# Two-layer network: modulated causal attention, mixture of experts, recurrent scan, feed-forward

A Trainium2 kernel in raw Bass, and a series of changes to it. Each change is traced through the code, then its result is given.

The kernel handles 16 sequences of 256 tokens as 8 chunks of 512, first through attention and a layer of eight routed experts plus a shared one, then through a recurrent scan and a feed-forward layer. `schedule` builds one list, `P.steps`, and the engine functions issue their share of each stage in the order of that list, with `weave` interleaving attention stages of neighbouring batches. `Ring` hands out PSUM banks and SBUF slots and records the signal that ends the slot's previous use, and the next user waits on it through `prior`. Each signal except `store` is a semaphore raised once per step, `at` turns a step into the count to wait for, and `Waits` omits a wait whose count that engine has already waited for. Values for matmuls are often split into a high part and a low remainder, kept in separate tiles.

## The inputs

The reference program's inputs, by name, type and shape:

~~~text
L0_attn_x: float32 [16, 256, 128]
L0_attn_w_q: float32 [128, 128]
L0_attn_w_k: float32 [128, 32]
L0_attn_w_v: float32 [128, 32]
L0_attn_w_o: float32 [128, 128]
L0_attn_norm_w: float32 [128]
L0_ffn_gate_w: float32 [128, 8]
L0_ffn_bias: float32 [8]
L0_ffn_up_w: float32 [8, 128, 512]
L0_ffn_up_b: float32 [8, 512]
L0_ffn_down_w: float32 [8, 512, 128]
L0_ffn_down_b: float32 [8, 128]
L0_ffn_sw_up: float32 [128, 512]
L0_ffn_sb_up: float32 [512]
L0_ffn_sw_down: float32 [512, 128]
L0_ffn_sb_down: float32 [128]
L0_c: float32 [16, 128]
L0_wmod: float32 [128, 768]
L1_attn_w_ln_z: float32 [128, 128]
L1_attn_b_ln_z: float32 [128]
L1_attn_w_dt: float32 [128, 128]
L1_attn_b_dt: float32 [128]
L1_attn_w_y: float32 [128, 128]
L1_attn_b_y: float32 [128]
L1_attn_w_yact: float32 [128, 128]
L1_attn_b_yact: float32 [128]
L1_attn_h0: float32 [128]
L1_attn_w_fc: float32 [512, 128]
L1_attn_b_fc: float32 [512]
L1_attn_w_fcact: float32 [512, 128]
L1_attn_b_fcact: float32 [512]
L1_attn_w_out: float32 [128, 512]
L1_attn_b_out: float32 [128]
L1_attn_g_sio: float32 [128]
L1_attn_g_ffn: float32 [128]
L1_ffn_W_r: float32 [128, 128]
L1_ffn_W_k: float32 [128, 128]
L1_ffn_W_v: float32 [128, 128]
L1_ffn_mu_r: float32 [128]
L1_ffn_mu_k: float32 [128]
L1_c: float32 [16, 128]
L1_wmod: float32 [128, 768]
~~~

## The kernel

This version passes the check below. Parts that the changes do not touch are left out, as marked.

~~~python
from contextlib import ExitStack
import numpy as np
import concourse.bass as bass
from concourse import mybir
F = mybir.dt.float32
R = mybir.dt.float32r
B16 = mybir.dt.bfloat16
ALU = mybir.AluOpType
ACT = mybir.ActivationFunctionType
AX = mybir.AxisListType
NB, S, D = 16, 256, 128
T = NB * S
CH = 512
NCH = T // CH
E, FF = 8, 512
NEG = -1.0e38
LAG, NG = 5, 7
C_ID, C_MEAN, C_RF, C_L, C_QM, C_KM, C_BM, C_ON, C_EPS = 0, 128, 256, 512, 576, 577, 578, 582, 586
NCONST = 590
def constants():
    c = np.zeros((128, NCONST), np.float32)
    c[:, C_ID:C_ID + 128] = np.eye(128)
# ... lines 23 to 45 left out
    m[:, 128:640] = np.tile(np.where(q[None, :] > q[:, None], NEG, 0.0), (1, 4))
    m[:, 640:1152] = np.tile(np.where(q[None, :] < q[:, None], NEG, 0.0), (1, 4))
    return c, m, sel
class Ring:
    def __init__(self, ids, ends=None):
        self.ids, self.n = list(ids), 0
        self.ends = dict(ends or {})
    def take(self, end):
        k = self.ids[self.n % len(self.ids)]
        self.n += 1
        prior, self.ends[k] = self.ends.get(k, ()), (end,)
        return k, prior
class Plan:
    def __init__(self):
        self.steps, self.count, self.nth, self.slot, self.prior = [], {}, {}, {}, {}
    def put(self, stage, *key):
        self.count[stage] = self.nth[(stage, *key)] = self.count.get(stage, 0) + 1
        self.steps.append((stage, *key))
    def take(self, ring, what, *key, end):
        self.slot[(what, *key)], self.prior[(what, *key)] = ring.take(end)
def pipeline(gens, depth):
    gens, live = list(gens), []
    while gens or live:
        if gens and len(live) < depth:
            live.append(gens.pop(0))
        for g in list(live):
            if next(g, 1) == 1:
                live.remove(g)
def weave(pairs):
    live = [[g, k, 0] for g, k in pairs]
    total = max(k for _, k, _ in live)
    for i in range(total):
        for x in live:
            while x[0] is not None and x[2] * total <= i * x[1]:
                x[2] += 1
                if next(x[0], 1) == 1:
                    x[0] = None
    for x in live:
        if x[0] is not None:
            for _ in x[0]:
                pass
SIGNALS = {
    "sg_exp": "silu", "silu": "silu", "silu_tp": "silu_t", "silu_T": "silu_t", "mod_mm": "modmm", "mod_cp": "modmm",
    "mod": "modmm", "vec_tp": "vecs", "vec": "vecs", "vec2": "vecs", "sel": "vecs", "x_tp": "load", "x_in": "load",
    "mean": "ln_mean", "xc": "ln_mean", "sq": "ln_sq", "var": "ln_var", "rs": "ln_rs", "normed": "ln_norm", "h": "ln_mod",
    "rsq": "rms_sq", "rvar": "rms_var", "rrs": "rms_rs", "xn": "rms_norm",
    "wq": "wq", "pj_mm": "pj", "pj_tt": "pj", "pj_th": "pj", "low": "pj_low", "v_mm": "pj_v", "va": "pj_v",
    "kz_d": "spread", "kz_p": "spread", "mx_mm": "mx", "mx_red": "mx", "mh": "mh", "qm_tp": "qm", "qm": "qm",
    "at_mm": "at", "at_exp": "at", "pv": "pv", "ot": "ot", "ot_tp": "nrm", "sn": "nrm", "st_tp": "st", "st": "st",
    "wo_mm": "wo", "wo_h": "wo", "att_x": "wo",
    "rt_mm": "rt_mm", "rt_lin": "rt_mm", "rt_sig": "rt_sig", "rt_sum": "rt_sum", "wst": "rt_out",
    "w_hi": "w_up", "lo_s": "w_ls", "lo_x": "w_lx",
    "hh": "split_h", "hl": "split_h", "rw_tp": "rows", "rw": "rows", "up": "up", "gelu": "up", "gh": "up", "gl_d": "up_d",
    "gl_p": "up_p", "wb_mm": "wb", "wb": "wb", "down": "down", "dn": "gather", "acc": "acc_add",
    "fin_tp": "fin0", "fin": "fin1", "fin_bk": "fin2", "moe_x": "fin3",
    "tw_tp": "tw", "tw_hi": "tw", "tw_lo": "tw_split",
    "z_mm": "rec", "z": "rec", "d_mm": "rec", "A": "rec", "Bz": "scan", "hs": "scan",
    "ya_mm": "ya", "ya": "ya", "y_mm": "y", "y": "y", "hy": "hy",
# ... lines 104 to 108 left out
def schedule():
    P = Plan()
    put, take = P.put, P.take
    R0 = Ring(range(8))
    XC, SQ, RS_ = Ring(range(6)), Ring(range(4)), Ring(range(4))
# ... lines 114 to 163 left out
    def first(c):
        take(R0, "load", c, end=("x_in", c))
        put("load", c)
        yield
        yield from layernorm(c, "a0", R0)
        yield from rmsnorm(c, "q", R0)
    pipeline([modulation()] + [first(c) for c in range(NCH)], NCH + 1)
    put("wq")
    XC, SQ, RS_ = (Ring(range(n), {k: r.ends[k] for k in range(n)}) for r, n in ((XC, 4), (SQ, 2), (RS_, 2)))
    RR = Ring([0, 1, 6], R0.ends)
    RV = Ring([7], R0.ends)
    RE = Ring([0, 1], {n: R0.ends[2 + 2 * n] + R0.ends[3 + 2 * n] for n in range(2)})
    LDT = Ring(range(2))
# ... lines 177 to 190 left out
    def maxima(b):
# ... lines 192 to 198 left out
        for h in range(2):
            take(RR, "qm", b, h, end=("qm", b, h))
            put("qm", b, h)
            yield
    def attend(b):
        for u in range(6):
            take(RE, "at", b, u, end=("at_exp", b, u))
            put("at", b, u)
            yield
    def combine(b):
        for h in range(2):
            take(RV, "pv", b, h, end=("ot", b, h))
            for j in range(4):
                put("pv", b, h, j)
                yield
            put("ot", b, h)
        for blk in range(2):
            take(RR, "nrm", b, blk, end=("sn", b, blk))
            put("nrm", b, blk)
            yield
        take(RR, "st", b, end=("st", b))
        put("st", b)
        yield
        take(RR, "wo", b, end=("wo_h", b))
        put("wo", b)
        yield
# ... lines 225 to 240 left out
    def norm_route(b):
        if b >= 3 and b % 2 == 1:
            yield from layernorm((b - 3) // 2, "f0", RR, False)
        if b >= 4 and b % 2 == 0:
            yield from route((b - 4) // 2, RR)
    projs = {}
    def stage1(b):
        if b < NB:
            if b == 0:
                projs[0] = project(0)
            if b % 2 == 0:
                yield from projs.pop(b // 2)
            put("spread", b)
            yield
            yield from maxima(b)
            if b % 2 and b + 1 < NB:
                projs[(b + 1) // 2] = p = project((b + 1) // 2)
                for _ in range(3):
                    next(p)
                    yield
    for _ in stage1(0):
        pass
    for b in range(NB + 1):
        weave([(stage1(b + 1), 20), (combine(b - 1) if b > 0 else iter(()), 12), (attend(b) if b < NB else iter(()), 6),
               (norm_route(b), 9)])
    ends = {**R0.ends, **{k: RR.ends[k] for k in (0, 1, 6)}, 7: RV.ends[7]}
    for n in range(2):
        ends[2 + 2 * n] = ends[3 + 2 * n] = RE.ends[n]
    RU, RD, RW, RS = Ring(range(4), ends), Ring(range(4, 6), ends), Ring([6], ends), Ring([7], ends)
    RAW = Ring(range(3))
    WTS, GF, GS, HS2 = Ring(range(2)), Ring(range(3)), Ring(range(NG)), Ring(range(2))
    WBS, TMPS, ACC, OUTN = (Ring(range(2)) for _ in range(4))
    order = [8] + list(range(8))
    def weights(ex):
        for kind in "ud":
            take(RAW, "raw", ex, kind, end=("lo_s" if ex == 8 else "lo_x", ex, kind))
            put("w_up", ex, kind)
            put("w_ls" if ex == 8 else "w_lx", ex, kind)
    def split_h(c):
        take(HS2, "hh", c, end=("up", c, 7, 3))
        put("split_h", c)
        yield
    def rows(c):
        take(WTS, "wts", c, end=("wb_mm", c, 7))
        take(RS, "rows", c, end=("rw", c))
        put("rows", c)
        yield
# ... lines 288 to 300 left out
    def second(c, ring, hold):
        yield from layernorm(c, "a1", ring, hold)
        if not hold:
            yield
        yield from rmsnorm(c, "g", ring, hold)
# ... lines 306 to 362 left out
    XC, SQ, RS_ = (Ring(range(n), {**r.ends, n - 1: t_moe, n - 2: t_moe}) for r, n in ((XC, 6), (SQ, 4), (RS_, 4)))
    ends = {**RU.ends, **RD.ends, **RW.ends, **RS.ends}
    R0 = Ring(range(7), ends)
    SZ, SD = (Ring(range(3), {k: t_moe for k in range(3)}) for _ in range(2))
# ... lines 367 to 374 left out
    def last():
        yield from finish(NCH - 1)
        yield from second(NCH - 1, RS, False)
# ... lines 378 to 403 left out
    def last_norm(c):
        while c not in added:
            yield
        yield from rmsnorm(c, "h", R0)
    YA, YT = SZ, SD
# ... lines 409 to 412 left out
    XH, XL = (Ring(range(2), {k: t_moe for k in range(2)}) for _ in range(2))
    scans = tuple(("hs", c) for c in range(NCH))
    HF, FA = (Ring(range(4), {k: scans for k in range(4)}) for _ in range(2))
    HH, HL = (Ring(range(8), {k: t_moe for k in range(8)}) for _ in range(2))
    def split_x(c):
        take(XH, "xh", c, end=("f_mm", c, 3))
        take(XL, "xl", c, end=("f_mm", c, 3))
        put("splx", c)
    def mlp_out(c):
        take(R0, "mo", c, end=("mo", c))
        put("mo", c)
# ... lines 424 to 439 left out
    MR, MK, UT, YO = SZ, SD, HF, FA
    KK, RA = Ring(range(2)), Ring(range(4))
# ... lines 442 to 470 left out
    def __init__(self, eng):
        self.eng, self.seen = eng, {}
    def wait_ge(self, sem, value):
        if self.seen.get(id(sem), 0) < value:
            self.eng.wait_ge(sem, value)
            self.seen[id(sem)] = value
def build(nc, i, out):
    ctx = ExitStack()
    with ctx:
        program(nc, i, out, ctx)
ROWS = [("L0_attn_norm_w", 1), ("L0_ffn_down_b", 8), ("L0_ffn_sb_down", 1), ("L0_ffn_up_b", 32),
# ... lines 482 to 485 left out
PLACE, NROW = {}, 0
# ... lines 487 to 489 left out
TURN = ((0, 2), (2, 4), (6, 1), (7, 4), (11, 4), (15, 4))
NAMES = ["L1_attn_w_ln_z", "L1_attn_w_dt", "L1_attn_w_y", "L1_attn_w_yact", "L1_ffn_W_r", "L1_ffn_W_k", "L1_ffn_W_v"]
def program(nc, i, out, ctx):
    P = schedule()
    slot, prior = P.slot, P.prior
    sems = {n: ctx.enter_context(nc.semaphore("s_" + n)) for n in SIGNALS}
    def at(signal, *key):
        return sems[signal], P.nth[(SIGNALS[signal], *key)]
    def sem(name):
        return ctx.enter_context(nc.semaphore(name))
# ... lines 500 to 509 left out
    def sb(name, shape, dt=F, where=None):
        return (where or ctx).enter_context(nc.sbuf_tensor(name, shape, dt))
    PS = ctx.enter_context(nc.psum_tensor("PS", [128, 4096], F))
    def bank(*use):
        k = slot[use]
        return PS[:, 512 * k:512 * k + 512]
    X = sb("X", [128, T])
    H = sb("H", [128, NB, S + 2])
    XN = sb("XN", [128, T])
    CT = sb("CT", [128, NCONST])
    ident = CT[:, C_ID:C_ID + 128]
    mean = CT[:, C_MEAN:C_MEAN + 128]
    SEL = sb("SEL", [16, E, 128], R)
    self_ = XN[0:16, T - E * 128:T]
    V = sb("V", [128, 64 + 4])
    MOD = sb("MOD", [128, 2, 6, 16])
# ... lines 526 to 532 left out
    def more(tag, where):
        return [a + [sb(f"{tag}{n}{k}", [128, CH], where=where) for k in range(2)] for n, a in zip(("xc", "sq", "rs"), keep)]
# ... lines 535 to 537 left out
    CM = sb("CM", [128, 1152], B16, part)
# ... lines 539 to 549 left out
    WQ = sb("WQ", [128, 4, 4, 32], where=part)
    WK = sb("WK", [128, 4, 32], where=part)
    VA = sb("VA", [128, 8, 4, 32], where=part)
    ldt = [sb(f"qt{k}", [128, CH], where=part) for k in range(2)]
    ldh = [sb(f"qr{k}", [128, CH], R, where=part) for k in range(2)]
    QS = [sb(f"QS{k}", [128, 4, CH], R, where=part) for k in range(2)]
    QM = [sb(f"QM{k}", [128, 4, S], R, where=part) for k in range(2)]
    KZ = [sb(f"KZ{k}", [128, 4, S], R, where=part) for k in range(2)]
    KS = sb("KS", [128, CH], R, where=part)
    MX = [sb(f"MX{k}", [128, 2, 4, 4], where=part) for k in range(2)]
    MH = [sb(f"MH{k}", [128, 2, 4, 4], R, where=part) for k in range(2)]
    MP = sb("MP", [128, 2, 4, 4, 32], where=part)
    PT1 = [sb(f"PB{k}", [128, 4, 4, 128], where=part) for k in range(2)]
    OT = sb("OT", [128, 4, S], where=part)
    SN = [sb(f"SN{k}", [128, 128], where=part) for k in range(2)]
    RC = [sb(f"RC{k}", [128, 16], where=part) for k in range(2)]
    ST = sb("ST", [128, S], where=part)
    GT, GE = (sb(n, [128, 4, 8, 8], where=part) for n in ("GT", "GE"))
    rf2 = CT[:, C_RF:C_RF + S].unsqueeze(1).to_broadcast([128, 2, S])
    SCALE = 1.0 / float(np.sqrt(np.float32(8)))
# ... lines 570 to 577 left out
    WT = [sb(f"WT{k}", [16, CH], R, moe) for k in range(2)]
    mab = sb("mab", [128, 2, 4], where=moe)
    GF = [sb(f"Gf{k}", [128, CH], where=moe) for k in range(3)]
    GH, GL = ([sb(f"G{n}{k}", [128, CH], R, moe) for k in range(NG)] for n in "hl")
# ... lines 582 to 585 left out
    WL = sb("WL", [128, 7, 128])
# ... lines 587 to 596 left out
    def scratch(s):
        return {"a0": scr_pre, "q": scr_pre, "f0": keep}.get(s, scr_l1 if s in ("h", "f1") else None)
    def xc_of(c, s):
        return (scratch(s) or scr_l1)[0][slot["xc", c, s]][:, :]
    def sq_of(what, c, s):
        return (scratch(s) or scr_l1)[1][slot[what, c, s]][:, :]
    def rs_of(what, c, s):
        return (scratch(s) or scr_l1)[2][slot[what, c, s]][:, :]
    def col(n):
        return CT[:, n:n + 1]
    def vec(name, k=0):
        return V[:, PLACE[name] + k:PLACE[name] + k + 1]
    def mod(l, k, b):
        return MOD[:, l, k, b:b + 1]
    def hc(c):
        return H[:, 2 * c:2 * c + 2, 1:S + 1]
    def hb(b):
        return H[:, b, 1:S + 1]
    def two(ap):
        return ap.rearrange("p (a n) -> p a n", a=2)
    def chunk(a, c):
        return a[:, CH * c:CH * c + CH]
    def wst(c):
        o = CH * c + (CH - 64 if c % 2 == 0 else 0)
        return XN[:, o:o + 64].rearrange("p (t e) -> p t e", e=16)
    def x_ready(c, s):
        return {"a0": ("x_in", c), "f0": ("att_x", 2 * c + 1), "a1": ("moe_x", c), "f1": ("l1_x", c)}[s]
    def h_ready(c, s):
        return {"q": ("h", c, "a0"), "g": ("h", c, "a1"), "h": ("hy", c)}[s]
    att_done = ("att_x", NB - 1)
    t_moe = (("down", NCH - 1, 7, 3), ("acc", NCH - 1, 7))
    def tensor(pe):
# ... lines 629 to 658 left out
        def ln_mean(c, s):
            w.wait_ge(*at(*x_ready(c, s)))
            for e in prior["ln_mean", c, s]:
                w.wait_ge(*at(*e))
            pe.matmul(bank("ln_mean", c, s), mean, chunk(X, c), start=True, stop=True).then_inc(sems["mean"], 1)
        def ln_var(c, s):
            w.wait_ge(*at("sq", c, s))
            for e in prior["ln_var", c, s]:
                w.wait_ge(*at(*e))
            pe.matmul(bank("ln_var", c, s), mean, sq_of("sq", c, s), start=True, stop=True).then_inc(sems["var"], 1)
        def rms_var(c, s):
            w.wait_ge(*at("rsq", c, s))
            for e in prior["rms_var", c, s]:
                w.wait_ge(*at(*e))
            pe.matmul(bank("rms_var", c, s), mean, sq_of("rsq", c, s), start=True, stop=True).then_inc(sems["rvar"], 1)
        def pj(c, g):
            wt = WQ[:, g] if g < 4 else WK[:, :, :]
            w.wait_ge(*at("xn", c, "q"))
            w.wait_ge(*at("wq"))
            for e in prior["pj", c, g]:
                w.wait_ge(*at(*e))
# ... lines 680 to 690 left out
        def mx(b, g, u):
# ... lines 692 to 704 left out
            w.wait_ge(ld_masks, 16)
            pe.matmul(diag, identb, mr, start=False, stop=True).then_inc(sems["mx_mm"], 1)
        def qm(b, h):
            bk = bank("qm", b, h)
# ... lines 709 to 715 left out
            m.then_inc(sems["qm_tp"], 1)
        def attend(b, u):
            k, kz, q = slot["at", b, u], KZ[b % 2], QM[b % 2]
            w.wait_ge(*at("qm", b, 1))
            for e in prior["at", b, u]:
                w.wait_ge(*at(*e))
            for h in range(2):
                bk = PS[:, 512 * (2 + 2 * k + h):512 * (2 + 2 * k + h) + 512]
                if u < 4:
                    pe.matmul(two(bk), kz[:, u, 0:128], q[:, 2 * h:2 * h + 2, :], start=True, stop=False)
                    m = pe.matmul(two(bk)[:, :, 0:128], identb, two(CM[:, 640:896]), start=False, stop=True)
                else:
                    pe.matmul(bk.rearrange("p (g n) -> p g n", g=4), kz[:, 2 * (u - 4) + h, 128:256], q[:, :, 128:256],
                              start=True, stop=False)
                    m = pe.matmul(bk, identb, CM[:, 640:1152], start=False, stop=True)
            m.then_inc(sems["at_mm"], 1)
        def pv(b, h, j):
            bk, p0, p1 = bank("pv", b, h), PT0[b % 2], PT1[b % 2]
            w.wait_ge(*at("at_exp", b, 5))
            w.wait_ge(*at("va", b // 2))
            for e in prior["pv", b, h]:
                w.wait_ge(*at(*e))
            pe.matmul(two(bk[32 * j:32 * j + 32]), VA[:, 2 * b % 8, j, :], p0[:, j, 2 * h:2 * h + 2, :], start=True, stop=False)
            pe.matmul(two(bk[32 * j:32 * j + 32])[:, :, 128:256], VA[:, (2 * b + 1) % 8, j, :], p1[:, j, 2 * h:2 * h + 2, :],
                      start=False, stop=True).then_inc(sems["pv"], 1)
        def nrm(b, blk):
            w.wait_ge(*at("ot", b, 1))
            for e in prior["nrm", b, blk]:
                w.wait_ge(*at(*e))
            for g in range(4):
                m = pe.transpose(bank("nrm", b, blk)[:, 128 * g:128 * g + 128], OT[:, g, 128 * blk:128 * blk + 128], ident)
            m.then_inc(sems["ot_tp"], 1)
        def st(b):
            for e in prior["st", b]:
                w.wait_ge(*at(*e))
            for blk in range(2):
                w.wait_ge(*at("sn", b, blk))
                m = pe.transpose(bank("st", b)[:, 128 * blk:128 * blk + 128], SN[blk][:, :], ident)
            m.then_inc(sems["st_tp"], 1)
# ... lines 755 to 773 left out
            for k in range(4):
                m = pe.transpose(bank("rows", c)[0:16, 128 * k:128 * k + 128], wst(c)[:, k, :], ident)
            m.then_inc(sems["rw_tp"], 1)
        def up(c, ex, k):
            s, bk, f = slot["hh", c], bank("up", c, ex, k), slice(128 * k, 128 * k + 128)
            w.wait_ge(*at("hl", c))
            w.wait_ge(*at("lo_s" if ex == 8 else "lo_x", ex, "u"))
            for e in prior["up", c, ex, k]:
                w.wait_ge(*at(*e))
            pe.matmul(bk, upl[:, ex, f], HH2[s][:, :], start=True, stop=False)
            pe.matmul(bk, uph[:, ex, f], HL2[s][:, :], start=False, stop=False)
            pe.matmul(bk, uph[:, ex, f], HH2[s][:, :], start=False, stop=True).then_inc(sems["up"], 1)
        def wb(c, ex):
            w.wait_ge(*at("rw", c))
            w.wait_ge(*at("sel"))
            for e in prior["wb_bk", c, ex]:
                w.wait_ge(*at(*e))
            pe.matmul(bank("wb_bk", c, ex), SEL[:, ex, :], WT[slot["wts", c]][:, :], start=True, stop=True
                      ).then_inc(sems["wb_mm"], 1)
        def down(c, ex, k):
            bk, g = bank("down", c, ex), slot["g", c, ex, k]
            w.wait_ge(*at("gl_p" if k == 3 else "gl_d", c, ex, k))
            w.wait_ge(*at("lo_s" if ex == 8 else "lo_x", ex, "d"))
            for e in prior["down", c, ex]:
                w.wait_ge(*at(*e))
            pe.matmul(bk, dnl[:, ex, k, :], GH[g][:, :], start=(k == 0), stop=False)
            pe.matmul(bk, dnh[:, ex, k, :], GL[g][:, :], start=False, stop=False)
            pe.matmul(bk, dnh[:, ex, k, :], GH[g][:, :], start=False, stop=(k == 3)).then_inc(sems["down"], 1)
        def fin0(c):
            w.wait_ge(*at("acc", c, 7))
# ... lines 804 to 815 left out
        def tw(n):
# ... lines 817 to 819 left out
            for k in range(kn):
                w.wait_ge(ld_w1[n], 16 if n > 2 else 16 * kn)
                m = pe.transpose(bank("tw", n)[:, 128 * k:128 * k + 128], win[:, k0 + k, :], ident)
            m.then_inc(sems["tw_tp"], 1)
# ... lines 824 to 838 left out
        def y(c):
            w.wait_ge(*at("hs", c))
            for e in prior["y_bk", c]:
                w.wait_ge(*at(*e))
            pe.matmul(bank("y_bk", c), wl["L1_attn_w_y"], chunk(bigB, c), start=True, stop=True).then_inc(sems["y_mm"], 1)
        def triple(bk, k, a, b, start, stop):
            pe.matmul(bk, WLl[:, k, :], a, start=start, stop=False)
            pe.matmul(bk, WLh[:, k, :], b, start=False, stop=False)
            return pe.matmul(bk, WLh[:, k, :], a, start=False, stop=stop)
# ... lines 848 to 854 left out
        def f_(c, k):
            for e in prior["f_bk", c, k]:
                w.wait_ge(*at(*e))
            triple(bank("f_bk", c, k), k, xh[slot["xh", c]][:, :], xl[slot["xl", c]][:, :], True, True
                   ).then_inc(sems["f_mm"], 1)
# ... lines 860 to 874 left out
        def mix4(c):
            w.wait_ge(*at("k_act", c))
            for e in prior["v1", c]:
                w.wait_ge(*at(*e))
            pe.matmul(bank("v1", c), wl["L1_ffn_W_v"], kk[slot["kk", c]][:, :], start=True, stop=True).then_inc(sems["v1_mm"], 1)
# ... lines 880 to 893 left out
    def vector(dve):
        w = Waits(dve)
        done = [0]
        def own(ins):
            done[0] += 1
            ins.then_inc(own_dve, 1)
            return own_dve, done[0]
# ... lines 901 to 907 left out
        def silu_t(l):
            w.wait_ge(*at("silu_tp", l))
            dve.tensor_copy(scT[:, l, :], bank("silu_t", l)[:, 0:16]).then_inc(sems["silu_T"], 1)
# ... lines 911 to 936 left out
        def ln_mean(c, s):
            w.wait_ge(*at("mean", c, s))
            for e in prior["xc", c, s]:
                w.wait_ge(*at(*e))
            dve.tensor_tensor(xc_of(c, s), chunk(X, c), bank("ln_mean", c, s), ALU.subtract).then_inc(sems["xc"], 1)
        def ln_norm(c, s):
            w.wait_ge(*at("rs", c, s))
            w.wait_ge(*at("sq", c, s))
            dve.tensor_tensor(xc_of(c, s), xc_of(c, s), rs_of("rs", c, s), ALU.mult).then_inc(sems["normed"], 1)
        def rms_norm(c, s):
# ... lines 947 to 949 left out
            w.wait_ge(*at(*h_ready(c, s)))
            if s == "q":
                w.wait_ge(*at("sel"))
            if s == "g":
                w.wait_ge(*at(*att_done))
                for ex, kind in ((7, "u"), (7, "d"), (6, "d")):
                    w.wait_ge(*at("lo_x", ex, kind))
                w.wait_ge(*at("wst", c))
                w.wait_ge(*at("wst", NCH - 1))
                w.wait_ge(*at("rw", c))
            if s == "h":
                w.wait_ge(*at("ya", c))
            dve.scalar_tensor_tensor(two(chunk(XN, c)), hc(c), weight, two(rs_of("rrs", c, s)), ALU.mult, ALU.mult
                                     ).then_inc(sems["xn"], 1)
        def pj(c, g):
            k = slot["ld", c, g]
            w.wait_ge(*at("pj_mm", c, g))
            for e in prior["ld", c, g]:
                w.wait_ge(*at(*e))
            dve.tensor_tensor(two(ldt[k][:, :]), two(bank("pj", c, g)), rf2, ALU.mult).then_inc(sems["pj_tt"], 1)
        def pj_low(c, g):
            k = slot["ld", c, g]
# ... lines 972 to 982 left out
            dve.scalar_tensor_tensor(dst, ldh[k][:, :].bitcast(F), sign, ldt[k][:, :], ALU.mult, ALU.add).then_inc(sems["low"], 1)
        def spread(b):
            w.wait_ge(*at("low", b // 2, 4))
            if b > 1:
# ... lines 987 to 998 left out
        def mh(b):
# ... lines 1000 to 1005 left out
            dve.tensor_copy(MP[:, :, :, :, 24], ht[:, :, :, :].bitcast(F))
            dve.tensor_tensor(MP[:, :, :, :, 25], mt[:, :, :, :], ht[:, :, :, :].bitcast(F), ALU.subtract).then_inc(sems["mh"], 1)
        def qm(b, h):
            n0 = S * (b % 2)
# ... lines 1010 to 1012 left out
            dve.tensor_tensor(QM[b % 2][:, 2 * h:2 * h + 2, :], two(bank("qm", b, h)),
                              QS[(b // 2) % 2][:, 2 * h:2 * h + 2, n0:n0 + S].bitcast(F), ALU.add).then_inc(sems["qm"], 1)
        def nrm(b, blk):
            v4 = bank("nrm", b, blk).rearrange("p (h d) -> p h d", d=32)
            w.wait_ge(*at("ot_tp", b, blk))
            if b:
                w.wait_ge(*at("st_tp", b - 1))
            t = own(dve.reciprocal(RC[blk][:, :], v4[:, :, 8]))
            w.wait_ge(*t)
            dve.tensor_tensor(SN[blk][:, :].rearrange("p (h d) -> p h d", d=8), v4[:, :, 0:8],
                              RC[blk][:, :].unsqueeze(2).to_broadcast([128, 16, 8]), ALU.mult).then_inc(sems["sn"], 1)
        def wo_(b):
            w.wait_ge(*at("wo_mm", b))
# ... lines 1026 to 1031 left out
        def late(c):
            return c == NCH - 1
        def cmp(c):
            if late(c):
                return (XN[:, T - 256:T].rearrange("p (t a b) -> p t a b", a=8, b=8),
                        XN[:, 0:256].rearrange("p (t a b) -> p t a b", a=8, b=8))
            return GT[:, :, :, :], GE[:, :, :, :]
        def rt_mm(c):
            w.wait_ge(*at("rt_mm", c))
            w.wait_ge(ld_gate, 32)
            dve.tensor_tensor(rank[:, :, :], bank("rt", c)[:, 0:32].rearrange("p (t e) -> p t e", e=8),
                              gbias[:, :].unsqueeze(1).to_broadcast([128, 4, 8]), ALU.add).then_inc(sems["rt_lin"], 1)
# ... lines 1044 to 1067 left out
        def rt_sum(c):
# ... lines 1069 to 1073 left out
            dve.reciprocal(wsum[:, :], wsum[:, :]).then_inc(sems["rt_sum"], 1)
        def rt_out(c):
            w.wait_ge(*at("rt_sum", c))
            t = own(dve.scalar_tensor_tensor(sc[:, :, :], sc[:, :, :], 0.1, wsum[:, :].unsqueeze(2).to_broadcast([128, 4, 8]),
# ... lines 1078 to 1084 left out
            dve.tensor_copy(wst(c)[:, :, 0:8], wh[:, :, :].bitcast(F))
            dve.tensor_tensor(wst(c)[:, :, 8:16], sc[:, :, :], wh[:, :, :].bitcast(F), ALU.subtract).then_inc(sems["wst"], 1)
        def split_h(c):
            s = slot["hh", c]
            w.wait_ge(*at("h", c, "f0"))
            w.wait_ge(*at(*att_done))
            for e in prior["hh", c]:
                w.wait_ge(*at(*e))
            dve.tensor_copy(two(HH2[s][:, :]), hc(c)).then_inc(sems["hh"], 1)
        def w_ls(ex, kind):
            raw = raws[slot["raw", ex, kind]]
            hi, lo = hi_lo(ex, kind)
            w.wait_ge(*at("w_hi", ex, kind))
            dve.tensor_tensor(lo, raw, hi.bitcast(F), ALU.subtract).then_inc(sems["lo_s"], 1)
        def up(c, ex, k):
            gf, gh = GF[slot["gf", c, ex, k]], GH[slot["g", c, ex, k]]
            w.wait_ge(*at("gelu", c, ex, k))
            w.wait_ge(*at(*att_done))
            for e in prior["g", c, ex, k]:
                w.wait_ge(*at(*e))
            dve.tensor_copy(gh[:, :], gf[:, :]).then_inc(sems["gh"], 1)
        def up_d(c, ex, k):
            gf, gh, gl = GF[slot["gf", c, ex, k]], GH[slot["g", c, ex, k]], GL[slot["g", c, ex, k]]
            w.wait_ge(*at("gh", c, ex, k))
            dve.tensor_tensor(gl[:, :], gf[:, :], gh[:, :].bitcast(F), ALU.subtract).then_inc(sems["gl_d"], 1)
        def gather(c, ex):
            bk, a = bank("down", c, ex), acc[slot["acc", c]]
            w.wait_ge(*at("down", c, ex, 3))
# ... lines 1113 to 1120 left out
            dve.scalar_tensor_tensor(tmps[slot["tm", c, ex]][:, :], bk, vec("L0_ffn_down_b", ex), wbs[slot["wb", c, ex]][:, :],
                                     ALU.add, ALU.mult).then_inc(sems["dn"], 1)
        def fin1(c):
            m, v = mab[:, c % 2, :], bank("fin0", c).rearrange("p (k d) -> p k d", k=4)
            w.wait_ge(*at("fin_tp", c))
# ... lines 1126 to 1144 left out
        def tw_split(n):
            k0, kn = TURN[n]
            hi, lo = (a[:, k0 - 7:k0 - 7 + kn, :].rearrange("p k d -> p (k d)") for a in (WLh, WLl))
            w.wait_ge(*at("tw_hi", n))
            dve.tensor_tensor(lo, bank("tw", n)[:, 0:128 * kn], hi.bitcast(F), ALU.subtract).then_inc(sems["tw_lo"], 1)
        def scan(c):
            A, Bv = chunk(bigA, c), chunk(bigB, c)
# ... lines 1152 to 1167 left out
        def splx(c):
            w.wait_ge(*at("xn", c, "h"))
            for e in prior["xh", c]:
                w.wait_ge(*at(*e))
            dve.tensor_copy(xh[slot["xh", c]][:, :], chunk(XN, c)).then_inc(sems["xh"], 1)
# ... lines 1173 to 1196 left out
        def mix1(c):
            a, k = sz[slot["mr", c]][:, :], sd[slot["mk", c]][:, :]
            w.wait_ge(*at("mix0", c))
            dve.scalar_tensor_tensor(two(a), hc(c), vec("L1_ffn_mu_r"), two(a), ALU.mult, ALU.add).then_inc(sems["mixr"], 1)
            dve.scalar_tensor_tensor(two(k), hc(c), vec("L1_ffn_mu_k"), two(k), ALU.mult, ALU.add).then_inc(sems["mixk"], 1)
        def mix5(c):
            u, bk, r = hf[slot["ut", c]], bank("v1", c), rr[slot["rr", c]]
# ... lines 1204 to 1208 left out
                o = slice(S * n, S * n + S)
                m = dve.scalar_tensor_tensor(u[:, o], bk[:, o], mod(1, 5, 2 * c + n), r[:, o], ALU.mult, ALU.mult)
            m.then_inc(sems["u"], 1)
        do = {"silu": silu, "silu_t": silu_t, "modmm": modmm, "vecs": vecs, "ln_mean": ln_mean, "ln_norm": ln_norm,
              "rms_norm": rms_norm, "pj": pj, "pj_low": pj_low, "spread": spread, "mx": mx, "mh": mh, "qm": qm, "nrm": nrm,
              "wo": wo_, "rt_mm": rt_mm, "rt_cmp": rt_cmp, "rt_tie": rt_tie, "rt_rank": rt_rank, "rt_sum": rt_sum,
              "rt_out": rt_out, "split_h": split_h, "w_ls": w_ls, "up": up, "up_d": up_d, "gather": gather, "fin1": fin1,
              "fin3": fin3, "tw_split": tw_split, "scan": scan, "y": y, "splx": splx, "f": f_, "mo": mo, "mix1": mix1, "mix5": mix5}
        for stage, *key in P.steps:
            if stage in do:
                do[stage](*key)
    def hi_lo(ex, kind):
        if kind == "u":
            return uph[:, ex, :], upl[:, ex, :]
        return dnh[:, ex].rearrange("p k h -> p (k h)"), dnl[:, ex].rearrange("p k h -> p (k h)")
    def scalar(act):
# ... lines 1225 to 1228 left out
        def silu(l):
            w.wait_ge(ld_c, 32)
            act.activation(sg[:, l, 0, :], cin[:, l, :], ACT.Exp, scale=-1.0).then_inc(sems["sg_exp"], 1)
        def load(c):
            w.wait_ge(*at("x_tp", c))
            act.activation(chunk(X, c), bank("load", c), ACT.Copy).then_inc(sems["x_in"], 1)
        def ln_sq(c, s):
            w.wait_ge(*at("xc", c, s))
            for e in prior["sq", c, s]:
                w.wait_ge(*at(*e))
            act.activation(sq_of("sq", c, s), xc_of(c, s), ACT.Square).then_inc(sems["sq"], 1)
# ... lines 1240 to 1245 left out
        def rms_sq(c, s):
            w.wait_ge(*at(*h_ready(c, s)))
            for e in prior["rsq", c, s]:
                w.wait_ge(*at(*e))
            act.activation(two(sq_of("rsq", c, s)), hc(c), ACT.Square).then_inc(sems["rsq"], 1)
        def rms_rs(c, s):
            w.wait_ge(*at("rvar", c, s))
            for e in prior["rrs", c, s]:
                w.wait_ge(*at(*e))
            act.activation(rs_of("rrs", c, s), bank("rms_var", c, s), ACT.Abs_reciprocal_sqrt,
                           bias=col(C_EPS + (1 if s == "q" else 2))).then_inc(sems["rrs"], 1)
        def pj(c, g):
            k = slot["ld", c, g]
            w.wait_ge(*at("pj_tt", c, g))
            for e in prior["ld", c, g]:
                w.wait_ge(*at(*e))
            act.activation(ldh[k][:, :], ldt[k][:, :], ACT.Copy).then_inc(sems["pj_th"], 1)
        def pj_v(c):
            w.wait_ge(*at("v_mm", c))
            w.wait_ge(zeroed, 3)
            if c > 1:
                w.wait_ge(*at("pv", 2 * c - 3, 1, 3))
            act.activation(VA[:, 4 * (c % 2):4 * (c % 2) + 4, :, 0:8],
                           bank("pj_v", c)[:, 0:128].rearrange("p (k j d) -> p k j d", k=4, j=4), ACT.Copy).then_inc(sems["va"], 1)
        def attend(b, u):
            k = slot["at", b, u]
            both = PS[:, 1024 * (1 + k):1024 * (1 + k) + 1024]
            w.wait_ge(*at("at_mm", b, u))
            if b > 1:
                w.wait_ge(*at("pv", b - 2, 1, 3))
            if b == 0:
                w.wait_ge(*at("mod_mm", 1))
            if b == 1:
                w.wait_ge(*at("x_tp", NCH - 1))
            if u < 4:
                m = act.activation(PT0[b % 2][:, u].rearrange("p g n -> p (g n)"), both, ACT.Exp, scale=SCALE)
            else:
                m = act.activation(PT1[b % 2][:, 2 * (u - 4):2 * (u - 4) + 2].rearrange("p j g n -> p (j g n)"), both,
                                   ACT.Exp, scale=SCALE)
            m.then_inc(sems["at_exp"], 1)
        def ot(b, h):
            w.wait_ge(*at("pv", b, h, 3))
            if b:
                w.wait_ge(*at("ot_tp", b - 1, 1))
            act.activation(OT[:, 2 * h:2 * h + 2, :], two(bank("pv", b, h)), ACT.Copy).then_inc(sems["ot"], 1)
        def st(b):
            w.wait_ge(*at("st_tp", b))
            if b:
                w.wait_ge(*at("wo_mm", b - 1))
            act.activation(ST[:, :], bank("st", b)[:, 0:S], ACT.Copy).then_inc(sems["st"], 1)
        def rt_sig(c):
            w.wait_ge(*at("rt_lin", c))
            if c:
                w.wait_ge(*at("wst", c - 1))
            act.activation(sc[:, :, :], rank[:, :, :], ACT.Sigmoid).then_inc(sems["rt_sig"], 1)
        def w_up(ex, kind):
            k = slot["raw", ex, kind]
            w.wait_ge(ld_raw[k], 16 * (1 + raw_turn(ex, kind)))
            w.wait_ge(*at(*att_done))
            act.activation(hi_lo(ex, kind)[0], raws[k], ACT.Copy).then_inc(sems["w_hi"], 1)
        def rows(c):
            w.wait_ge(*at("rw_tp", c))
# ... lines 1308 to 1310 left out
            act.activation(WT[slot["wts", c]][:, :], bank("rows", c)[0:16, :], ACT.Copy).then_inc(sems["rw"], 1)
        def up(c, ex, k):
            bias = vec("L0_ffn_sb_up", k) if ex == 8 else vec("L0_ffn_up_b", 4 * ex + k)
            w.wait_ge(*at("up", c, ex, k))
            w.wait_ge(*at("vec"))
            w.wait_ge(*at(*att_done))
            for e in prior["gf", c, ex, k]:
                w.wait_ge(*at(*e))
            act.activation(GF[slot["gf", c, ex, k]][:, :], bank("up", c, ex, k), ACT.Gelu, bias=bias).then_inc(sems["gelu"], 1)
        def wb(c, ex):
            w.wait_ge(*at("wb_mm", c, ex))
            for e in prior["wb", c, ex]:
                w.wait_ge(*at(*e))
            act.activation(wbs[slot["wb", c, ex]][:, :], bank("wb_bk", c, ex), ACT.Copy).then_inc(sems["wb"], 1)
# ... lines 1325 to 1370 left out
        def mix6(c):
            w.wait_ge(*at("o_tp", c))
            for e in prior["yo", c]:
                w.wait_ge(stored[e[1]] if e[0] == "store" else at(*e)[0], 16 if e[0] == "store" else at(*e)[1])
            act.activation(fa[slot["yo", c]], bank("o_bk", c), ACT.Copy).then_inc(sems["yo"], 1)
        do = {"silu": silu, "load": load, "ln_sq": ln_sq, "ln_rs": ln_rs, "rms_sq": rms_sq, "rms_rs": rms_rs, "pj": pj,
# ... lines 1377 to 1388 left out
    raw_uses = [s[1:] for s in P.steps if s[0] == "w_up"]
    def raw_turn(ex, kind):
        return raw_uses.index((ex, kind)) // 3
    def gpsimd(pool):
        w = Waits(pool)
        for n, (name, k) in enumerate(ROWS):
            if n % 3:
                pool.dma_start(vin[PLACE[name]:PLACE[name] + k, :], row_source(name)).then_inc(ld_rows_pool, 16)
        pool.memset(H[:, :, 0:1], 0.0)
        pool.memset(WQ[:, :, :, :], 0.0).then_inc(zeroed, 1)
        pool.memset(WK[:, :, :], 0.0)
        pool.memset(VA[:, :, :, :], 0.0).then_inc(zeroed, 1)
        w.wait_ge(zeroed, 2)
        pool.memset(VA[:, :, :, 8:9], 1.0).then_inc(zeroed, 1)
        def ln_mod(c, s):
            l, ks, kc = {"a0": (0, 0, 1), "f0": (0, 3, 4), "a1": (1, 0, 1), "f1": (1, 3, 4)}[s]
            w.wait_ge(*at("normed", c, s))
# ... lines 1406 to 1417 left out
            m.then_inc(sems["h"], 1)
        def wq():
            w.wait_ge(zeroed, 2)
            w.wait_ge(ld_wqkv, 48)
            for k in range(3):
                pool.tensor_copy(WQ[:, :, :, 8 * k:8 * k + 8], wqkv[:, 0:128].rearrange("p (g j d) -> p g j d", g=4, j=4))
                m = pool.tensor_copy(WK[:, :, 8 * k:8 * k + 8], wqkv[:, 128:160].rearrange("p (j d) -> p j d", j=4))
            m.then_inc(sems["wq"], 1)
            pool.memset(MP[:, :, :, :, :], 0.0).then_inc(zeroed, 1)
        def spread(b):
            w.wait_ge(*at("low", b // 2, 4))
            if b > 1:
                w.wait_ge(*at("at_mm", b - 2, 5))
            for j in range(2, 4):
                m = pool.tensor_scalar(KZ[b % 2][:, j, :], KS[:, S * (b % 2):S * (b % 2) + S].bitcast(F), col(C_BM + j),
                                       col(C_ON + j), ALU.mult, ALU.add)
            m.then_inc(sems["kz_p"], 1)
        def split_h(c):
            s = slot["hh", c]
            w.wait_ge(*at("hh", c))
            pool.tensor_tensor(two(HL2[s][:, :]), hc(c), two(HH2[s][:, :]).bitcast(F), ALU.subtract).then_inc(sems["hl"], 1)
        def w_lx(ex, kind):
            hi, lo = hi_lo(ex, kind)
            w.wait_ge(*at("w_hi", ex, kind))
            pool.tensor_tensor(lo, raws[slot["raw", ex, kind]], hi.bitcast(F), ALU.subtract).then_inc(sems["lo_x"], 1)
        def up_p(c, ex, k):
            gf, gh, gl = GF[slot["gf", c, ex, k]], GH[slot["g", c, ex, k]], GL[slot["g", c, ex, k]]
            w.wait_ge(*at("gh", c, ex, k))
            pool.tensor_tensor(gl[:, :], gf[:, :], gh[:, :].bitcast(F), ALU.subtract).then_inc(sems["gl_p"], 1)
        def acc_add(c, ex):
            a = acc[slot["acc", c]]
            w.wait_ge(*at("dn", c, ex))
            if ex:
                w.wait_ge(*at("acc", c, ex - 1))
            pool.tensor_tensor(a[:, :], a[:, :], tmps[slot["tm", c, ex]][:, :], ALU.add).then_inc(sems["acc"], 1)
        def hy(c):
            w.wait_ge(*at("y", c))
            w.wait_ge(*at("h", c, "a1"))
            pool.tensor_tensor(hc(c), hc(c), two(sd[slot["y", c]][:, :]), ALU.add).then_inc(sems["hy"], 1)
        def splx(c):
            w.wait_ge(*at("xh", c))
# ... lines 1459 to 1462 left out
        def f_(c, k):
# ... lines 1464 to 1466 left out
            pool.tensor_tensor(hl[slot["hl1", c, k]][:, :], hf[slot["hf", c, k]], hh[slot["hh1", c, k]][:, :].bitcast(F),
                               ALU.subtract).then_inc(sems["hl1"], 1)
        def mix0(c):
            xp = H[:, 2 * c:2 * c + 2, 0:S]
            w.wait_ge(*at("h", c, "f1"))
            w.wait_ge(*at("vec2"))
            for e in prior["mr", c]:
                w.wait_ge(*at(*e))
            pool.tensor_scalar(two(sz[slot["mr", c]][:, :]), xp, omr, 0.0, ALU.mult, ALU.add)
            for e in prior["mk", c]:
                w.wait_ge(*at(*e))
            pool.tensor_scalar(two(sd[slot["mk", c]][:, :]), xp, omk, 0.0, ALU.mult, ALU.add).then_inc(sems["mix0"], 1)
        def mix5(c):
            u = hf[slot["ut", c]]
            w.wait_ge(*at("u", c))
            pool.tensor_tensor(u, chunk(X, c), u, ALU.add).then_inc(sems["ux"], 1)
        do = {"ln_mod": ln_mod, "wq": wq, "spread": spread, "split_h": split_h, "w_lx": w_lx, "up_p": up_p, "acc_add": acc_add,
              "hy": hy, "splx": splx, "f": f_, "mix0": mix0, "mix5": mix5}
        for stage, *key in P.steps:
            if stage in do:
                do[stage](*key)
    def sync(sp):
        w = Waits(sp)
# ... lines 1490 to 1507 left out
        sp.dma_start(gbias[:, :], i["L0_ffn_bias"].partition_broadcast(128)).then_inc(ld_gate, 16)
        def w_up(ex, kind):
            k = slot["raw", ex, kind]
            for e in prior["raw", ex, kind]:
                w.wait_ge(*at(*e))
            w.wait_ge(*at("va", NCH - 2))
            if kind == "u":
                sp.dma_start(raws[k], i["L0_ffn_up_w"][ex] if ex < 8 else i["L0_ffn_sw_up"]).then_inc(ld_raw[k], 16)
            else:
                src = i["L0_ffn_down_w"][ex] if ex < 8 else i["L0_ffn_sw_down"]
                sp.dma_start(raws[k].rearrange("p (k h) -> p k h", k=4), src.rearrange("(k p) h -> p k h", p=128)
                             ).then_inc(ld_raw[k], 16)
        def tw(n):
            k0, kn = TURN[n]
            w.wait_ge(*at("up", NCH - 1, 7, 3))
            if n < 3:
                for k in range(k0, k0 + kn):
# ... lines 1525 to 1530 left out
        def mix6(c):
            w.wait_ge(*at("yo", c))
            sp.dma_start(od[c], fa[slot["yo", c]].rearrange("p (k d) -> p k d", k=4)).then_inc(stored[c], 16)
# ... lines 1534 to 1545 left out
_ORDER = ['L0_attn_x', 'L0_attn_w_q', 'L0_attn_w_k', 'L0_attn_w_v', 'L0_attn_w_o', 'L0_attn_norm_w', 'L0_ffn_gate_w',
# ... lines 1547 to 1551 left out
def kernel(**inputs):
# ... lines 1553 to 1562 left out
    for name, a in given.items():
        arrays["in_" + name] = a
        args[name] = nc.dram_tensor("in_" + name, a.shape, mybir.dt.from_np(a.dtype), kind="ExternalInput").ap()
    out = nc.dram_tensor("out_0", (NB, S, D), F, kind="ExternalOutput").ap()
# ... lines 1567 to 1570 left out
~~~

## The check

Each version is built for the chip and then run in the instruction-level simulator with its race detector on. The run must end, and the outputs must be finite and agree with the reference within bounds. A version can fail by a data race (a PSUM bank conflict among them), a semaphore race, a deadlock, NaN or inf, wrong values, a read of memory that it has not written, or a refusal by the build. The simulator fills memory that was never written with NaN and refuses most reads of bytes that still belong to an earlier tile.

## Change 1, to the kernel above

This one passes the check and is taken as given; a later change starts from it.

~~~diff
--- before.py
+++ after.py
@@ -261,7 +261,7 @@
     for _ in stage1(0):
         pass
     for b in range(NB + 1):
-        weave([(stage1(b + 1), 20), (combine(b - 1) if b > 0 else iter(()), 12), (attend(b) if b < NB else iter(()), 6),
+        weave([(stage1(b + 1), 20), (combine(b - 1) if b > 0 else iter(()), 8), (attend(b) if b < NB else iter(()), 6),
                (norm_route(b), 9)])
     ends = {**R0.ends, **{k: RR.ends[k] for k in (0, 1, 6)}, 7: RV.ends[7]}
     for n in range(2):
~~~

## Change 2, to the kernel above

~~~diff
--- before.py
+++ after.py
@@ -94,7 +94,7 @@
     "at_mm": "at", "at_exp": "at", "pv": "pv", "ot": "ot", "ot_tp": "nrm", "sn": "nrm", "st_tp": "st", "st": "st",
     "wo_mm": "wo", "wo_h": "wo", "att_x": "wo",
     "rt_mm": "rt_mm", "rt_lin": "rt_mm", "rt_sig": "rt_sig", "rt_sum": "rt_sum", "wst": "rt_out",
-    "w_hi": "w_up", "lo_s": "w_ls", "lo_x": "w_lx",
+    "w_up": "w_up", "w_hi": "w_up", "w_lo": "w_up",
     "hh": "split_h", "hl": "split_h", "rw_tp": "rows", "rw": "rows", "up": "up", "gelu": "up", "gh": "up", "gl_d": "up_d",
     "gl_p": "up_p", "wb_mm": "wb", "wb": "wb", "down": "down", "dn": "gather", "acc": "acc_add",
     "fin_tp": "fin0", "fin": "fin1", "fin_bk": "fin2", "moe_x": "fin3",
@@ -273,9 +273,8 @@
     order = [8] + list(range(8))
     def weights(ex):
         for kind in "ud":
-            take(RAW, "raw", ex, kind, end=("lo_s" if ex == 8 else "lo_x", ex, kind))
+            take(RAW, "raw", ex, kind, end=("w_lo", ex, kind))
             put("w_up", ex, kind)
-            put("w_ls" if ex == 8 else "w_lx", ex, kind)
     def split_h(c):
         take(HS2, "hh", c, end=("up", c, 7, 3))
         put("split_h", c)
@@ -777,7 +776,7 @@
         def up(c, ex, k):
             s, bk, f = slot["hh", c], bank("up", c, ex, k), slice(128 * k, 128 * k + 128)
             w.wait_ge(*at("hl", c))
-            w.wait_ge(*at("lo_s" if ex == 8 else "lo_x", ex, "u"))
+            w.wait_ge(*at("w_lo", ex, "u"))
             for e in prior["up", c, ex, k]:
                 w.wait_ge(*at(*e))
             pe.matmul(bk, upl[:, ex, f], HH2[s][:, :], start=True, stop=False)
@@ -793,7 +792,7 @@
         def down(c, ex, k):
             bk, g = bank("down", c, ex), slot["g", c, ex, k]
             w.wait_ge(*at("gl_p" if k == 3 else "gl_d", c, ex, k))
-            w.wait_ge(*at("lo_s" if ex == 8 else "lo_x", ex, "d"))
+            w.wait_ge(*at("w_lo", ex, "d"))
             for e in prior["down", c, ex]:
                 w.wait_ge(*at(*e))
             pe.matmul(bk, dnl[:, ex, k, :], GH[g][:, :], start=(k == 0), stop=False)
@@ -953,7 +952,7 @@
             if s == "g":
                 w.wait_ge(*at(*att_done))
                 for ex, kind in ((7, "u"), (7, "d"), (6, "d")):
-                    w.wait_ge(*at("lo_x", ex, kind))
+                    w.wait_ge(*at("w_lo", ex, kind))
                 w.wait_ge(*at("wst", c))
                 w.wait_ge(*at("wst", NCH - 1))
                 w.wait_ge(*at("rw", c))
@@ -1091,11 +1090,13 @@
             for e in prior["hh", c]:
                 w.wait_ge(*at(*e))
             dve.tensor_copy(two(HH2[s][:, :]), hc(c)).then_inc(sems["hh"], 1)
-        def w_ls(ex, kind):
+        def w_up(ex, kind):
+            if ex != 8:
+                return
             raw = raws[slot["raw", ex, kind]]
             hi, lo = hi_lo(ex, kind)
             w.wait_ge(*at("w_hi", ex, kind))
-            dve.tensor_tensor(lo, raw, hi.bitcast(F), ALU.subtract).then_inc(sems["lo_s"], 1)
+            dve.tensor_tensor(lo, raw, hi.bitcast(F), ALU.subtract).then_inc(sems["w_lo"], 1)
         def up(c, ex, k):
             gf, gh = GF[slot["gf", c, ex, k]], GH[slot["g", c, ex, k]]
             w.wait_ge(*at("gelu", c, ex, k))
@@ -1212,7 +1213,7 @@
         do = {"silu": silu, "silu_t": silu_t, "modmm": modmm, "vecs": vecs, "ln_mean": ln_mean, "ln_norm": ln_norm,
               "rms_norm": rms_norm, "pj": pj, "pj_low": pj_low, "spread": spread, "mx": mx, "mh": mh, "qm": qm, "nrm": nrm,
               "wo": wo_, "rt_mm": rt_mm, "rt_cmp": rt_cmp, "rt_tie": rt_tie, "rt_rank": rt_rank, "rt_sum": rt_sum,
-              "rt_out": rt_out, "split_h": split_h, "w_ls": w_ls, "up": up, "up_d": up_d, "gather": gather, "fin1": fin1,
+              "rt_out": rt_out, "split_h": split_h, "w_up": w_up, "up": up, "up_d": up_d, "gather": gather, "fin1": fin1,
               "fin3": fin3, "tw_split": tw_split, "scan": scan, "y": y, "splx": splx, "f": f_, "mo": mo, "mix1": mix1, "mix5": mix5}
         for stage, *key in P.steps:
             if stage in do:
@@ -1436,10 +1437,12 @@
             s = slot["hh", c]
             w.wait_ge(*at("hh", c))
             pool.tensor_tensor(two(HL2[s][:, :]), hc(c), two(HH2[s][:, :]).bitcast(F), ALU.subtract).then_inc(sems["hl"], 1)
-        def w_lx(ex, kind):
+        def w_up(ex, kind):
+            if ex == 8:
+                return
             hi, lo = hi_lo(ex, kind)
             w.wait_ge(*at("w_hi", ex, kind))
-            pool.tensor_tensor(lo, raws[slot["raw", ex, kind]], hi.bitcast(F), ALU.subtract).then_inc(sems["lo_x"], 1)
+            pool.tensor_tensor(lo, raws[slot["raw", ex, kind]], hi.bitcast(F), ALU.subtract).then_inc(sems["w_lo"], 1)
         def up_p(c, ex, k):
             gf, gh, gl = GF[slot["gf", c, ex, k]], GH[slot["g", c, ex, k]], GL[slot["g", c, ex, k]]
             w.wait_ge(*at("gh", c, ex, k))
@@ -1480,7 +1483,7 @@
             u = hf[slot["ut", c]]
             w.wait_ge(*at("u", c))
             pool.tensor_tensor(u, chunk(X, c), u, ALU.add).then_inc(sems["ux"], 1)
-        do = {"ln_mod": ln_mod, "wq": wq, "spread": spread, "split_h": split_h, "w_lx": w_lx, "up_p": up_p, "acc_add": acc_add,
+        do = {"ln_mod": ln_mod, "wq": wq, "spread": spread, "split_h": split_h, "w_up": w_up, "up_p": up_p, "acc_add": acc_add,
               "hy": hy, "splx": splx, "f": f_, "mix0": mix0, "mix5": mix5}
         for stage, *key in P.steps:
             if stage in do:
~~~

The change folds `w_ls` and `w_lx` into stage `w_up`, where Vector handles `ex == 8`, GpSimd handles the other experts, and both increment one semaphore, `w_lo`. Two things are to be checked: whether each awaited `w_lo` count implies that the named expert's `lo` is written, whichever engine finishes first, and whether a `raws` slot is reloaded only after its own subtraction has read it.

`order` starts with expert 8, so `("w_lo", 8, "u")` is count 1, `(8, "d")` is 2 and `(0, "u")` is 3. The first two increments come from Vector and the third from GpSimd. GpSimd's `w_up(0, "u")` waits only on `w_hi`, which the scalar engine raises after reading slot 2, a slot with no earlier user. No line in it waits for Vector's two subtractions or for the sync engine to have passed a wait. GpSimd can therefore raise `w_lo` from 0 to 1 while Vector is still at earlier steps. The matmul `up` for `ex == 8` then passes its wait for 1 with `upl[:, 8]` unwritten: a count does not name an expert.

`RAW` has three slots: `(8, "u")` takes 0, `(8, "d")` takes 1, `(0, "u")` takes 2, and `(0, "d")` takes 0 again. Its prior is `("w_lo", 8, "u")`, so the sync engine waits for `w_lo` at 1 before it reloads slot 0. Vector's subtraction or GpSimd's can satisfy that wait. If GpSimd's does, the load can overwrite `raws[0]` before Vector has read it. Two unordered engines raise one semaphore across this wait.

Verdict: it fails with a semaphore race.

Result: the version failed with a semaphore race.

~~~text
SemaphoreRace: Pool (I-11345) increments semaphore 156:s_w_lo from 2 to 3 and is not ordered after SP (I-11987)'s wait for it >= 1, which can be met by DVE (I-6962) (incremented it to 1) and also by this update: on hardware the wait may pass after either.
~~~

## Change 3, on top of change 1

~~~diff
--- before.py
+++ after.py
@@ -208,8 +208,8 @@
     def combine(b):
         for h in range(2):
             take(RV, "pv", b, h, end=("ot", b, h))
-            for j in range(4):
-                put("pv", b, h, j)
+            for blk in range(2):
+                put("pv", b, h, blk)
                 yield
             put("ot", b, h)
         for blk in range(2):
@@ -729,15 +729,20 @@
                               start=True, stop=False)
                     m = pe.matmul(bk, identb, CM[:, 640:1152], start=False, stop=True)
             m.then_inc(sems["at_mm"], 1)
-        def pv(b, h, j):
+        def pv(b, h, blk):
             bk, p0, p1 = bank("pv", b, h), PT0[b % 2], PT1[b % 2]
             w.wait_ge(*at("at_exp", b, 5))
             w.wait_ge(*at("va", b // 2))
             for e in prior["pv", b, h]:
                 w.wait_ge(*at(*e))
-            pe.matmul(two(bk[32 * j:32 * j + 32]), VA[:, 2 * b % 8, j, :], p0[:, j, 2 * h:2 * h + 2, :], start=True, stop=False)
-            pe.matmul(two(bk[32 * j:32 * j + 32])[:, :, 128:256], VA[:, (2 * b + 1) % 8, j, :], p1[:, j, 2 * h:2 * h + 2, :],
-                      start=False, stop=True).then_inc(sems["pv"], 1)
+            for j in range(4):
+                o = two(bk[32 * j:32 * j + 32])
+                if blk == 0:
+                    m = pe.matmul(o, VA[:, 2 * b % 8, j, :], p0[:, j, 2 * h:2 * h + 2, :], start=True, stop=False)
+                else:
+                    m = pe.matmul(o[:, :, 128:256], VA[:, (2 * b + 1) % 8, j, :], p1[:, j, 2 * h:2 * h + 2, :],
+                                  start=False, stop=True)
+            m.then_inc(sems["pv"], 1)
         def nrm(b, blk):
             w.wait_ge(*at("ot", b, 1))
             for e in prior["nrm", b, blk]:
@@ -1264,7 +1269,7 @@
             w.wait_ge(*at("v_mm", c))
             w.wait_ge(zeroed, 3)
             if c > 1:
-                w.wait_ge(*at("pv", 2 * c - 3, 1, 3))
+                w.wait_ge(*at("pv", 2 * c - 3, 1, 1))
             act.activation(VA[:, 4 * (c % 2):4 * (c % 2) + 4, :, 0:8],
                            bank("pj_v", c)[:, 0:128].rearrange("p (k j d) -> p k j d", k=4, j=4), ACT.Copy).then_inc(sems["va"], 1)
         def attend(b, u):
@@ -1272,7 +1277,7 @@
             both = PS[:, 1024 * (1 + k):1024 * (1 + k) + 1024]
             w.wait_ge(*at("at_mm", b, u))
             if b > 1:
-                w.wait_ge(*at("pv", b - 2, 1, 3))
+                w.wait_ge(*at("pv", b - 2, 1, 1))
             if b == 0:
                 w.wait_ge(*at("mod_mm", 1))
             if b == 1:
@@ -1284,7 +1289,7 @@
                                    ACT.Exp, scale=SCALE)
             m.then_inc(sems["at_exp"], 1)
         def ot(b, h):
-            w.wait_ge(*at("pv", b, h, 3))
+            w.wait_ge(*at("pv", b, h, 1))
             if b:
                 w.wait_ge(*at("ot_tp", b - 1, 1))
             act.activation(OT[:, 2 * h:2 * h + 2, :], two(bank("pv", b, h)), ACT.Copy).then_inc(sems["ot"], 1)
~~~

The change regroups `pv` into one step per key block, each issuing four `j` matmuls and one increment, and renumbers the waits in `pj_v`, `attend` and `ot`. Two things are to be checked: whether the second block's matmuls accumulate onto the first's in each quadrant of the `pv` bank, and whether every `pv` wait covers the last read or write that it must cover.

`bk[32 * j:32 * j + 32]` is quadrant `j` of bank 7, and each `VA` operand has 32 columns, so one matmul writes one quadrant. Block 0 issues four `start=True` matmuls over all 512 columns; block 1 issues four `start=False` matmuls on columns 128-255 and 384-511. The Trainium skill, page "PSUM — Partial Sum Buffer", says that a starting matmul clears the written-bits only in the quadrants it writes, and that groups in different quadrants are independent. The printed takes that can fall between the two blocks use `RR` (banks 0, 1, 6) or `RE` (banks 2 to 5), and `RV` gives up bank 7 only at `("ot", b, h)`. Block 1 therefore finds its bits set and adds, quadrant by quadrant.

The count is now 4b + 2h + blk + 1, raised by the `j` = 3 matmul; the same page has matmuls complete in program order, so it covers all four. `ot` waits for `(b, h, 1)`, after all eight matmuls of that `h`. `(2 * c - 3, 1, 1)` and `(b - 2, 1, 1)` are the fourth and last steps of their batches, after every read of `VA`, `PT0` and `PT1` there. `prior["pv", b, h]` still keeps `h` = 1 behind `ot(b, 0)`.

Verdict: it passes the check.

Result: the version passed the check.

## Change 4, to the kernel above

~~~diff
--- before.py
+++ after.py
@@ -1284,7 +1284,7 @@
                                    ACT.Exp, scale=SCALE)
             m.then_inc(sems["at_exp"], 1)
         def ot(b, h):
-            w.wait_ge(*at("pv", b, h, 3))
+            w.wait_ge(*at("pv", b, h, 1))
             if b:
                 w.wait_ge(*at("ot_tp", b - 1, 1))
             act.activation(OT[:, 2 * h:2 * h + 2, :], two(bank("pv", b, h)), ACT.Copy).then_inc(sems["ot"], 1)
~~~

The change makes the scalar engine's `ot` wait on `pv` step `(b, h, 1)` instead of `(b, h, 3)` before it copies the `pv` bank into `OT`. Two things are to be checked: whether all four 32-partition groups of the bank hold finished sums when the copy reads them, and whether the tensor engine writes no quadrant of that bank while the copy is reading it.

Each `pv` step raises the count once, and step `(b, h, j)` writes partitions 32j to 32j + 31 of bank 7. For `(0, 0)` the four steps are counts 1 to 4, and `ot` now waits for 2. The copy reads `two(bank("pv", b, h))`, which is all 128 partitions and 512 columns. Count 2 says that quadrants 0 and 1 are finished; it says nothing of partitions 64-127.

In the weave of trip 1, `pv(0, 0, 2)` comes at `i` = 4 just before `attend` step `(1, 1)`, `pv(0, 0, 3)` at `i` = 5, and `ot(0, 0)` at `i` = 7 before `attend` step `(1, 2)`. The scalar engine's wait for `at_mm` of `(1, 1)` covers `j` = 2, but it precedes `j` = 3 in the tensor queue. The other wait in `ot` is under `if b:`, false here. The two matmuls of `j` = 3 can be writing partitions 96-127 of bank 7 while the activation reads them. The Trainium skill, page "PSUM — Partial Sum Buffer", says that two engines on one bank and quadrant collide without arbitration, so the copy is unsafe on the chip too.

Verdict: it fails with a data race.

Result: the version failed with a data race.

~~~text
PsumBankConflict: PSUM bank conflict (core 0): Activation READ(PS) and the earlier PE WRITE(PS) both use PSUM bank 7, partitions 96-127, and nothing orders them: the earlier instruction is PE instruction #193 and engine Activation is only synchronized with PE instructions through #191. Two engines may not access one 2048-byte PSUM bank within the same 32-partition quadrant at the same time, reads included and whether or not their bytes overlap (here partitions 96-127 on PE and 0-127 on Activation): the bank is one single-ported RAM per partition and the hardware does not arbitrate. On trn2 the NEFF runs to completion and NRT reports TRAINIUM_NC_ERROR_TYPE_PSUM_COLLISION (NRT_EXEC_COMPLETED_WITH_ERR, code 1004), a colliding read can return corrupted data and a colliding Activation or DVE write is mostly dropped; measured for every pairing of a PE write, an Activation read or write and a DVE read or write in one block, clean across quadrants and across banks. Order the two with a semaphore wait, or put them on different banks. (neuron-cc's scheduler fences such pairs, in a pass concourse does not run; Tile serializes the accesses to each PSUM bank.)
[cut]
~~~
